# A change to a kernel

A Trainium2 kernel in raw Bass. Each change is traced through the code before it is run; then its result is given, and at the end why.

## The inputs

From the reference program:

~~~python
kernel_name = 'mk_adaln_d1_jaxref_r8_fc0b66'
~~~

The reference program's inputs, by name, type and shape:

~~~text
L0_attn_x: float32 [8, 1024, 128]
L0_attn_ln1_w: float32 [128]
L0_attn_ln1_b: float32 [128]
L0_attn_q_w: float32 [64, 128]
L0_attn_q_b: float32 [64]
L0_attn_k_w: float32 [64, 128]
L0_attn_k_b: float32 [64]
L0_attn_v_w: float32 [128, 128]
L0_attn_v_b: float32 [128]
L0_attn_o_w: float32 [128, 128]
L0_attn_o_b: float32 [128]
L0_attn_ln2_w: float32 [128]
L0_attn_ln2_b: float32 [128]
L0_attn_f1_w: float32 [512, 128]
L0_attn_f1_b: float32 [512]
L0_attn_f2_w: float32 [128, 512]
L0_attn_f2_b: float32 [128]
L0_ffn_gate_w: float32 [16, 128]
L0_ffn_gate_bias: float32 [16]
L0_ffn_w1: float32 [16, 64, 128]
L0_ffn_w2: float32 [16, 128, 64]
L0_ffn_w3: float32 [16, 64, 128]
L0_ffn_ws1: float32 [64, 128]
L0_ffn_ws2: float32 [128, 64]
L0_ffn_ws3: float32 [64, 128]
L0_c: float32 [8, 128]
L0_wmod: float32 [128, 768]
~~~

## The kernel

This version passes the check below. Parts that the changes do not touch are left out, as marked.

~~~python
from contextlib import ExitStack
import concourse.bass as bass
from concourse import mybir
F32 = mybir.dt.float32
F32R = mybir.dt.float32r
BF16 = mybir.dt.bfloat16
ALU = mybir.AluOpType
ACT = mybir.ActivationFunctionType
AX = mybir.AxisListType
P = 128
D = 128
F = 64
NSEQ = 8
STEPS = 8
TILES = 4
W = TILES * P
E = 16
NG = 4
UNITS = 8
ALLU = UNITS + 1
# ... lines 21 to 26 left out
MLP_SLOT = 6
LATE = 3
# ... lines 29 to 32 left out
ROW_SA, ROW_CA, ROW_GA = range(3)
def layer_kernel(nc, a):
    x_v = a["x"].rearrange("(q s t p) d -> q s p t d", q=2, s=STEPS, t=TILES)
    out_v = a["out"].rearrange("(q s t p) d -> q s p t d", q=2, s=STEPS, t=TILES)
    with ExitStack() as ctx:
        def sb(name, shape, dt=F32):
            return ctx.enter_context(nc.sbuf_tensor(name, shape, dt))
# ... lines 40 to 46 left out
        carry = sb("carry", [P, STEPS])
# ... lines 48 to 51 left out
        ob_row = sb("ob_row", [P, D])
# ... lines 53 to 57 left out
        modr = sb("modr", [P, 3, NSEQ, D])
# ... lines 59 to 61 left out
        vb_row = sb("vb_row", [P, D])
        f1bias = sb("f1bias", [P, FC])
        wqk = sb("wqk", [P, P])
        wv = sb("wv", [P, D])
# ... lines 66 to 68 left out
        w1_h = sb("w1_h", [P, ALLU, P], F32R)
        w1_l = sb("w1_l", [P, ALLU, P], F32R)
        w3_h = sb("w3_h", [P, UNITS, P], F32R)
        w3_l = sb("w3_l", [P, UNITS, P], F32R)
        w2 = sb("w2", [P, ALLU, P])
        xa = sb("xa", [P, 2, TILES, D])
        xb = sb("xb", [P, 2, TILES, D])
        u = sb("u", [P, 2, TILES, D])
        h = sb("h", [P, 2, TILES, D])
        hb = sb("hb", [P, 2, TILES, D])
        u1 = sb("u1", [P, 2, TILES, D])
        u1T = sb("u1T", [P, 2, W])
        rqk = sb("rqk", [P, 2, W])
        qT = sb("qT", [P, W])
        kT = sb("kT", [P, W])
        kt = sb("kt", [P, TILES, P])
        v1 = sb("v1", [P, 2, TILES, D + 1])
# ... lines 86 to 92 stand in the diff
        u2T_l = sb("u2T_l", [P, 2, W], F32R)
        gf = sb("gf", [P, GF, W])
        y2 = sb("y2", [P, 2, W])
        xg = sb("xg", [P, 2, TILES, D])
        X = sb("X", [P, 2, TILES, D])
        Xo = sb("Xo", [P, 2, TILES, D])
        h2T = sb("h2T", [P, 2, W])
        h2_h = sb("h2_h", [P, 2, W], F32R)
        h2_l = sb("h2_l", [P, 2, W], F32R)
# ... lines 102 to 122 left out
        gu = sb("gu", [P, LATE, W])
# ... lines 124 to 126 left out
        o = sb("o", [P, 2, TILES, D])
# ... lines 128 to 130 left out
        psA, psB, psC, psY = psAB[:, 0, :], psAB[:, 1, :], psCY[:, 0, :], psCY[:, 1, :]
        psR = ps("psR", [P, 2, W])
        psP = ps("psP", [P, 2, W])
        banks = [psA[:, :], psB[:, :], psC[:, :], psY[:, :], psR[:, 0, :], psR[:, 1, :], psP[:, 0, :], psP[:, 1, :]]
# ... lines 135 to 137 left out
            return (psAB if s == 0 and t % 2 else psP)[:, :, 0:P]
        def sums_of(s, t):
            return psCY if s == 0 and t % 2 else psR
# ... lines 141 to 147 stand in the diff
            return psP[:, q, :] if p else (psA, psB)[q][:, :]
        def qk_bank(p, q):
            return psP[:, q, :] if p > 1 else (psC[:, :], psY[:, :] if p else psR[:, 1, :])[q]
# ... lines 151 to 168 left out
        names = """u_ready h_ready hb_ready u1_ready u1T_ps u1T_ready qk_ps qk_relu qT_ready
            kT_ready v_ps v_ready kt_ps kt_ready sc_ps sc_ready num_ps den_ready rden_ready x1_ready state_sum
            state_ready u2_ready u2b_ready u2T_ps u2hi u2lo x1_gated xg_ready f1_ps gelu_done f2_ps y2_ready
            y2T_ps X_ready Xo_ready u3_ready u3b_ready u3T_ps h2_ready h2hi h2lo gate_ps tanh_done route comb_ready
            comb_ps w1_ps w3_ps silu_done gu_ready hid_ready w2_ps y_ready
            yT_ps out_ready""".split()
        S = {n: sem(n) for n in names}
        (u_ready, h_ready, hb_ready, u1_ready, u1T_ps, u1T_ready, qk_ps, qk_relu, qT_ready,
         kT_ready, v_ps, v_ready, kt_ps, kt_ready, sc_ps, sc_ready, num_ps, den_ready, rden_ready, x1_ready, state_sum,
         state_ready, u2_ready, u2b_ready, u2T_ps, u2hi, u2lo, x1_gated, xg_ready, f1_ps, gelu_done, f2_ps, y2_ready,
         y2T_ps, X_ready, Xo_ready, u3_ready, u3b_ready, u3T_ps, h2_ready, h2hi, h2lo, gate_ps, tanh_done, route, comb_ready,
         comb_ps, w1_ps, w3_ps, silu_done, gu_ready, hid_ready, w2_ps, y_ready,
# ... lines 181 to 188 left out
            iteration(STEPS - 1, None, None, None)
        row_order = sorted(range(NSEQ), key=lambda b: b % (NSEQ // 2))
        def seq(s, q):
# ... lines 192 to 210 stand in the diff
        raw_f1 = g
        raw_sh = hid
        raw_qk = wqk
# ... lines 214 to 221 left out
        SMALL = [(flat(wmod)[:, 0:6 * D], "wmod")]
        ATTN = [(vecs[:, :], "vecs"), (f1b[:, :], "f1b"), (raw_vw, "v_w"), (raw_owT, "o_wT"), (raw_qk[:, :], "qk_wT"), (ident[:, :], "ident"),
                (causal[:, :], "causal"), (carry[:, :], "carry"), (raw_f1[:, 0, :], "f1_wT"),
                (ob_row[:, :], "o_b_row"), (gb_row[:, :], "gate_b_row")]
        MOE = [(flat(raw_w1), "w1T"), (flat(raw_w3), "w3T"), (w2[:, 0:UNITS, :].rearrange("p a b -> p (a b)"), "w2T"),
               (raw_sh[:, 0, 0:P], "ws13T"), (w2[F:P, UNITS, :], "ws2T"), (f2[:, :, :].rearrange("p a b -> p (a b)"), "f2_wT"),
               (gate_w[:, :], "gate_wT"), (lower[:, :], "lower")]
        SPLITS = [(w[:, 0:UNITS, :].rearrange("p a b -> p (a b)"), l[:, 0:UNITS, :].rearrange("p a b -> p (a b)"), raw)
                  for w, l, raw in ((w1_h, w1_l, flat(raw_w1)), (w3_h, w3_l, flat(raw_w3)))]
        SPLITS += [(w1_h[:, UNITS, :], w1_l[:, UNITS, :], raw_sh[:, 0, 0:P])]
        block = ctx.enter_context(nc.Block())
        @block.sync
        def _(sp):
            def rows_of(view, q, s):
                return view[q, bass.ds(s, 1), :, :, :].rearrange("o p t d -> (o p) t d")
            def load_x(dst, loaded, s):
                for q in range(2):
                    sp.dma_start(dst[:, q, :, :], rows_of(x_v, q, s)).then_inc(loaded[q], 16)
            def get(places, done):
                for dst, name in places:
                    sp.dma_start(dst, a[name]).then_inc(done, 16)
            def spread(c, first, last):
                for i in range(first, last):
                    q, uu = i // UNITS, i % UNITS
                    if i >= RING:
                        sp.wait_ge(hid_ready, 2 * ALLU * c + position(c, 0, i - RING) + 1)
                    for k in range(2):
                        sp.dma_start(cbuf[F * k:F * k + F, i % RING, :],
                                     a["comb_rows"][2 * uu + k, q, :].partition_broadcast(F)).then_inc(cbuf_in[i % RING], 16)
            def comb_out(c):
                sp.wait_ge(combF_ready, c + 1)
                if c:
                    sp.wait_ge(hid_ready, 2 * ALLU * c - 1)
# ... lines 255 to 257 left out
            get([(cT[:, :], "cT")], cT_in)
            get(SMALL, small_in)
            load_x(xa, xa_in, 0)
            get(ATTN, attn_in)
            get(MOE, moe_in)
            sp.wait_ge(u_ready, 1)
            load_x(xa, xa_in, 1)
            def iteration(c, s, p, m):
# ... lines 266 to 273 left out
                if c is not None:
                    spread(c, 5, 2 * UNITS)
# ... lines 276 to 291 left out
        def _(pe):
            def product(out, w_h, w_l, x_h, x_l, start=True, stop=True):
                pe.matmul(out, w_h, x_h, start=start, stop=False)
                pe.matmul(out, w_l, x_h, start=False, stop=False)
                return pe.matmul(out, w_h, x_l, start=False, stop=stop)
# ... lines 297 to 299 left out
            for b in row_order:
                pe.matmul(banks[b][:, 0:3 * D], cspread[:, b // TILES, b % TILES, :], wm[:, 0:3 * D],
                          start=True, stop=True).then_inc(s_modr_ps, 1)
            pe.wait_ge(s_modr_cp, NSEQ - 2)
            for j in range(4):
                last = pe.matmul(psA[:, j * NSEQ:(j + 1) * NSEQ], wm[:, (2 + j) * D:(3 + j) * D], silu_c[:, :],
# ... lines 306 to 308 left out
            pe.matmul(psB[:, 0:D], raw_vw, raw_owT, start=True, stop=True)
            pe.matmul(psC[:, 0:1], raw_qk[:, :], vecs[:, LN1B:LN1B + 1], start=True, stop=True)
            for c in range(FC):
                last = pe.matmul(psC[:, 8 + c:9 + c], raw_f1[:, 0, c * P:(c + 1) * P], vecs[:, LN2B:LN2B + 1],
# ... lines 313 to 315 left out
            pe.matmul(psR[:, 0, 0:D], ln1b_sp, wvo, start=True, stop=False)
            pe.matmul(psR[:, 0, 0:D], vb_sp, raw_owT, start=False, stop=True).then_inc(s_vb_ps, 1)
# ... lines 318 to 326 left out
            def p_v(p, q):
                pe.wait_ge(u1T_ready, 2 * p + (q + 1 if p > 1 else 2))
                for t in range(TILES):
                    cols = slice(t * P, (t + 1) * P)
                    last = pe.matmul(v_bank(p, q)[:, cols], u1T[:, q, cols], wv[:, :], start=True, stop=True)
# ... lines 332 to 345 left out
            def a_scores(c, s, t):
# ... lines 347 to 352 left out
                elif s:
                    pe.wait_ge(sc_ready, TILES * s + t)
                elif t == 1:
# ... lines 356 to 358 left out
                cols = slice(t * P, (t + 1) * P)
                for q in range(2):
                    rows = slice(F * q, F * q + F)
                    last = pe.matmul(scores_of(s, t)[:, q, :], kT[rows, cols], qT[rows, cols], start=True, stop=True)
                last.then_inc(sc_ps, 1)
            def a_sums(s, t):
                nums, kv = nums_of(s, t), kv_of(s, t)
                if t == 0:
                    pe.wait_ge(v_ready, 2 * s + 2)
                    pe.wait_ge(state_ready, s + 1)
                    if not (isinstance(s, int) and s == 0):
                        pe.wait_ge(tanh_done, s)
# ... lines 371 to 381 stand in the diff
                    pe.matmul(nums[:, q, :], scT[:, t, q, :], v1[:, q, t, :], start=True, stop=False)
# ... lines 383 to 390 stand in the diff
                transposes(psR[:, q, :], un[:, q, :, :], u2T_ps)
            def a_f1(s, i):
                q, j = i // FC, i % FC
# ... lines 394 to 397 left out
                product((psA, psB)[i % 2][:, :], f1_h[:, j, :], f1_l[:, j, :], u2T_h[:, q, :],
                        u2T_l[:, q, :]).then_inc(f1_ps, 1)
            def a_f1_pair(c, s):
                pe.wait_ge(u2hi, 2 * s + 1)
                for j, bank in enumerate((psA, psB)):
# ... lines 403 to 409 stand in the diff
                for j, bank in enumerate((psA, psB)):
                    pe.matmul(bank[:, :], f1_h[:, j, :], u2T_l[:, 0, :], start=False, stop=True).then_inc(f1_ps, 1)
            def a_f2(s, i):
                q, j = i // FC, i % FC
                pe.wait_ge(gelu_done, 2 * FC * s + i + 1)
                pe.matmul(psR[:, q, :], f2[:, j, :], gf[:, i % GF, :], start=(j == 0), stop=(j == FC - 1)).then_inc(f2_ps, 1)
            def a_y2T(s, q):
                pe.wait_ge(y2_ready, 2 * s + q + 1)
                for t in range(TILES):
                    last = pe.transpose(psR[:, q, t * P:(t + 1) * P], y2[:, q, t * P:(t + 1) * P], ident[:, :])
                last.then_inc(y2T_ps, 1)
            def a_transpose3(s, q):
                pe.wait_ge(u3b_ready if q else u3_ready, s + 1)
                transposes(psR[:, q, :], un[:, q, :, :], u3T_ps)
            def a_gate(s):
                for k in range(8):
                    if k % TILES == 0:
                        pe.wait_ge(h2_ready, 2 * s + 1 + k // TILES)
                    last = pe.matmul(psR[:, 0, k * E:(k + 1) * E], h2T[:, k // TILES, (k % TILES) * P:(k % TILES + 1) * P],
                                     gate_w[:, :], start=True, stop=True)
                last.then_inc(gate_ps, 1)
            def a_comb(s):
                pe.wait_ge(comb_ready, s + 1)
                pe.transpose(psR[:, 0, 0:P], comb[:, :, :].rearrange("p e k -> p (e k)"), ident[:, :]).then_inc(comb_ps, 1)
            def c_up(c, n, s):
                q, uu = unit(c, n)
                if n % ALLU == 0:
# ... lines 437 to 461 stand in the diff
                if n == ALLU:
                    pe.wait_ge(y_ready, 2 * c + 1)
                if n == 0 and s is None:
                    pe.wait_ge(out_ready, 2 * c)
                rows = slice(0, P) if uu < UNITS else slice(F, P)
                pe.matmul(psY[:, :], w2[rows, uu, :], hid[rows, (2 * ALLU * c + n) % HIDS, :], start=(n % ALLU == 0),
                          stop=(n % ALLU == ALLU - 1)).then_inc(w2_ps, 1)
# ... lines 469 to 488 left out
            def iteration(c, s, p, m):
                for n in range(2 * ALLU + 2):
                    mlp = n == MLP_SLOT and s is not None
                    shared = unit(c, n)[1] == UNITS
                    if mlp:
# ... lines 494 to 496 left out
                        for i in range(2 * FC + 2):
                            if i == 0:
                                a_f1_pair(c, s)
                            elif 2 <= i < 2 * FC:
# ... lines 501 to 519 left out
                    if c is not None and 1 <= n < 2 * ALLU and not mlp:
# ... lines 521 to 549 left out
                    if p is not None and n == 2 * ALLU + 1:
# ... lines 551 to 571 left out
        def _(act):
            act.wait_ge(cT_in, 16)
            act.activation(silu_c[:, :], cT[:, :], ACT.Silu).then_inc(s_silu, 1)
            def normalise(dst, src, name, q):
                for t in range(TILES):
                    k = q * TILES + t
                    last = act.activation(dst[:, q, t, :], src[:, q, t, :], ACT.Identity, scale=rstd[name][:, k:k + 1],
# ... lines 579 to 582 left out
            def modulation_copies(first, last):
                for i in range(first, last):
                    b = row_order[i]
                    act.wait_ge(s_modr_ps, i + 1)
                    act.activation(modr[:, :, b, :], banks[b][:, 0:3 * D].rearrange("p (r d) -> p r d", r=3),
# ... lines 588 to 604 left out
            def p_kt(p):
                act.wait_ge(kt_ps, p + 1)
                act.activation(kt[:, :, :].rearrange("p t d -> p (t d)"), psP[:, 0, :], ACT.Copy).then_inc(kt_ready, 1)
# ... lines 608 to 613 left out
            def a_gelu(s, i):
# ... lines 615 to 617 left out
                act.activation(gf[:, i % GF, :], (psA, psB)[i % 2][:, :], ACT.Gelu,
                               bias=f1bias[:, i % FC:i % FC + 1]).then_inc(gelu_done, 1)
            def a_y2(s, q):
# ... lines 621 to 624 left out
                act.activation(y2[:, q, :], psR[:, q, :], ACT.Identity, scale=modc[:, GA, bass.ds(b, 1)],
                               bias=gaf2b[:, bass.ds(b, 1)]).then_inc(y2_ready, 1)
            def a_h2(s, q):
                act.wait_ge(u3T_ps, 2 * s + q + 1)
                b = seq(s, q)
                act.activation(h2T[:, q, :], psR[:, q, :], ACT.Identity, scale=modc[:, CB, bass.ds(b, 1)],
                               bias=modc[:, SB, bass.ds(b, 1)]).then_inc(h2_ready, 1)
            def a_h2hi(s, q):
                act.wait_ge(h2_ready, 2 * s + q + 1)
                act.activation(h2_h[:, q, :], h2T[:, q, :], ACT.Copy).then_inc(h2hi, 1)
            def a_tanh(s):
                act.wait_ge(gate_ps, s + 1)
                act.activation(th[:, :, :].rearrange("p k e -> p (k e)"), psR[:, 0, 0:8 * E], ACT.Tanh,
                               scale=0.5).then_inc(tanh_done, 1)
            def a_combF(s):
                act.wait_ge(comb_ps, s + 1)
                if s:
                    act.wait_ge(combD_in, 16 * s)
                act.activation(combF[:, :], psR[:, 0, 0:P], ACT.Copy).then_inc(combF_ready, 1)
# ... lines 644 to 657 stand in the diff
                               scale=modc[:, GB, bass.ds(seq(c, q), 1)]).then_inc(y_ready, 1)
            tables_of(ACT.Exp)
            modulation_copies(0, NSEQ)
# ... lines 661 to 672 left out
            def iteration(c, s, p, m):
                for n in range(2 * ALLU + 2):
                    if n == MLP_SLOT and s is not None:
# ... lines 676 to 682 left out
                    else:
                        if c is not None and n == ALLU + 2:
                            c_y(c, 0)
                        if c is not None and 1 <= n < 2 * ALLU:
# ... lines 687 to 713 left out
                    if c is not None and n == (2 if c == LAST else 1):
# ... lines 715 to 724 left out
        def _(pool):
# ... lines 726 to 729 left out
            def inv_std(name, s):
                pool.wait_ge(mv_done[name], s + 1)
                pool.tensor_tensor(ve[name][:, :], mv[name][:, :, 1], eps[:, :], ALU.add).then_inc(ve_done[name], 1)
                pool.tensor_tensor(negm[name][:, :], mv[name][:, :, 0], minus[:, :], ALU.mult).then_inc(negm_done[name], 1)
                pool.wait_ge(ve_done[name], s + 1)
                pool.tensor_tensor(rstd[name][:, :], ve[name][:, :], expo[:, :], ALU.pow).then_inc(rstd_done[name], 1)
                pool.wait_ge(negm_done[name], s + 1)
                pool.wait_ge(rstd_done[name], s + 1)
                pool.tensor_tensor(shift[name][:, :], negm[name][:, :], rstd[name][:, :], ALU.mult).then_inc(shift_done[name], 1)
            def modrow(r, s, q):
                row = modr[:, r, bass.ds(seq(s, q), 1), :]
                return row.to_broadcast([P, TILES, D])
            def p_hb(s, p, q):
                pool.wait_ge(h_ready, 2 * p + 2)
                if s is not None:
                    pool.wait_ge(x1_ready, TILES * s + TILES)
                pool.tensor_tensor(hb[:, q, :, :], h[:, q, :, :], wide(ob_row[:, :]), ALU.add).then_inc(hb_ready, 1)
            def a_gate_x1(s, q):
                pool.wait_ge(x1_ready, TILES * s + TILES)
                pool.tensor_tensor(xg[:, q, :, :], x1[:, q, :, :], modrow(ROW_GA, s, q), ALU.mult).then_inc(x1_gated, 1)
            def a_mix(s, q):
                pool.wait_ge(x1_gated, 2 * s + q + 1)
                pool.wait_ge(xb_in[q], 16 * s + 16)
                pool.tensor_tensor(xg[:, q, :, :], xg[:, q, :, :], xb[:, q, :, :], ALU.add).then_inc(xg_ready, 1)
            def a_h2lo(s, q):
                pool.wait_ge(h2hi, 2 * s + q + 1)
                pool.tensor_tensor(h2_l[:, q, :], h2T[:, q, :], h2_h[:, q, :].bitcast(F32), ALU.subtract).then_inc(h2lo, 1)
            inv_std("x", 0)
            inv_std("h", 0)
            pool.wait_ge(attn_in, 16 * len(ATTN))
            pool.wait_ge(u1_ready, 2)
            for q in range(2):
                p_hb(None, 0, q)
# ... lines 763 to 769 left out
            inv_std("x", 1)
            split_lo(1)
            def iteration(c, s, p, m):
                for n in range(2 * ALLU + 2):
                    if s is not None and n == 4:
                        inv_std("x1", s)
                    if s is not None and n == MLP_SLOT and c is not None:
                        pool.wait_ge(u2_ready, s + 1)
                    if p is not None and n == MLP_SLOT and c is not None:
                        p_hb(s, p, 0)
                        p_hb(s, p, 1)
                    if m is not None and n == MLP_SLOT and c is not None:
                        inv_std("x", m)
                        pool.wait_ge(h_ready, 2 * m + 2)
                    if s is not None and n == MLP_SLOT:
                        if c is None:
                            pool.wait_ge(u2_ready, 1)
# ... lines 787 to 792 stand in the diff
                            pool.wait_ge(s_modr, NSEQ // 2 + 1 + s // 2)
                        a_gate_x1(s, 0)
                        a_mix(s, 0)
# ... lines 796 to 811 stand in the diff
        def _(dve):
            link = [0]
            def chain(ins):
# ... lines 815 to 824 left out
            def normalise(dst, src, name, q):
                for t in range(TILES):
                    k = q * TILES + t
                    last = dve.tensor_scalar(dst[:, q, t, :], src[:, q, t, :], mv[name][:, k, 0:1],
                                             rstd[name][:, k:k + 1], ALU.subtract, ALU.mult)
                return last
            def m_stats(m, k):
                if k % TILES == 0:
                    dve.wait_ge(xa_in[k // TILES], 16 * m + 16)
# ... lines 834 to 842 stand in the diff
                                                        in1=modr[:, ROW_CA, seq(m, q), :], op0=ALU.subtract, op1=ALU.mult)
                    if m or q:
                        last.then_inc(u_ready, 1)
            def m_h(m, q):
                dve.wait_ge(rstd_done["x"], m + 1)
                if m:
                    dve.wait_ge(hb_ready, 2 * m)
                dve.wait_ge(u_ready, 2 * m + q if m else 1)
                for t in range(TILES):
                    k = q * TILES + t
                    last = dve.scalar_tensor_tensor(out=h[:, q, t, :], in0=u[:, q, t, :], scalar=rstd["x"][:, k:k + 1],
                                                    in1=modr[:, ROW_SA, seq(m, q), :], op0=ALU.mult, op1=ALU.add)
                last.then_inc(h_ready, 1)
            def p_stats(p, q):
                dve.wait_ge(h_ready, 2 * p + q + 1)
                for t in range(TILES):
                    last = bn("h", h[:, q, t, :], q * TILES + t)
                if q:
                    last.then_inc(st_done["h"], 1)
                    aggregate("h", p)
# ... lines 863 to 868 left out
            def p_v(p, q):
                dve.wait_ge(v_ps, 2 * p + q + 1)
                dve.tensor_tensor(v1[:, q, :, 0:D], v_bank(p, q).rearrange("p (t d) -> p t d", t=TILES),
                                  wide(vb_row[:, :]), ALU.add).then_inc(v_ready, 1)
            def p_elu_half(q, k):
                dve.wait_ge(qk_relu, q + 1)
                own, rows = slice(F * q, F * q + F), slice(F * k, F * k + F)
                dve.scalar_tensor_tensor(out=(qT, kT)[k][own, :], in0=eqk[q][rows, :], scalar=1.0, in1=rqk[rows, q, :],
                                         op0=ALU.min, op1=ALU.add).then_inc(kT_ready if k else qT_ready, 1)
            def p_elu(p, q):
# ... lines 879 to 881 left out
                own = slice(F * q, F * q + F)
                for k, dst in enumerate((qT, kT)):
                    rows = slice(F * k, F * k + F)
                    dve.scalar_tensor_tensor(out=dst[own, :], in0=eqk[q][rows, :], scalar=1.0, in1=rqk[rows, q, :],
                                             op0=ALU.min, op1=ALU.add).then_inc(kT_ready if k else qT_ready, 1)
# ... lines 887 to 892 stand in the diff
                if t == 0:
                    dve.wait_ge(hb_ready, 2 * s + 2)
                    dve.wait_ge(state_ready, s + 1)
# ... lines 896 to 903 stand in the diff
                dve.wait_ge(rden_ready, n)
                for q in range(2):
# ... lines 906 to 915 stand in the diff
                    last = bn("x1", x1[:, q, t, :], q * TILES + t)
                if t == TILES - 1:
                    last.then_inc(st_done["x1"], 1)
# ... lines 919 to 921 left out
            def a_u2hi(s, q):
                dve.wait_ge(u2T_ps, 2 * s + q + 1)
                dve.tensor_copy(u2T_h[:, q, :], psR[:, q, :]).then_inc(u2hi, 1)
            def a_u2lo(s, q):
                dve.wait_ge(u2hi, 2 * s + q + 1)
                dve.tensor_tensor(u2T_l[:, q, :], psR[:, q, :], u2T_h[:, q, :].bitcast(F32), ALU.subtract).then_inc(u2lo, 1)
            def a_X(s, q):
# ... lines 929 to 934 left out
                dve.tensor_tensor(X[:, q, :, :], psR[:, q, :].rearrange("p (t d) -> p t d", t=TILES), xg[:, q, :, :],
                                  ALU.add).then_inc(X_ready, 1)
# ... lines 937 to 945 left out
            def a_route(s, link):
# ... lines 947 to 958 left out
                if link == 0:
                    dve.tensor_scalar(score[:, :, :], th[:, :, :], 0.5, 0.5, ALU.mult, ALU.add)
                    last = dve.scalar_tensor_tensor(out=biased[:, :, :], in0=th[:, :, :], scalar=0.5, in1=wide(gb_row[:, :], 8),
                                                    op0=ALU.mult, op1=ALU.add)
                elif link == 1:
                    last = dve.tensor_reduce(gmax[:, :], biased[:, :, :].rearrange("p k (g e) -> p (k g) e", g=NG), AX.X, ALU.max)
                elif link == 2:
                    dve.tensor_tensor(gt[:, :, :, :], other, own, ALU.is_gt)
                    last = dve.tensor_tensor(ge[:, :, :, :], other, own, ALU.is_ge)
                elif link == 3:
                    last = dve.tensor_tensor(ge_f, ge_f, low, ALU.mult)
                elif link == 4:
                    last = dve.tensor_tensor(gt_f, gt_f, ge_f, ALU.max)
                elif link == 5:
                    last = dve.tensor_reduce(rank[:, :], gt[:, :, :, :].rearrange("p k g e -> p (k g) e"), AX.X, ALU.add)
                elif link == 6:
                    last = dve.tensor_scalar(penalty[:, :, :].rearrange("p k g -> p (k g)"), rank[:, :], 1.5, MASKED,
                                             ALU.is_ge, ALU.mult)
                elif link == 7:
                    pen = penalty[:, :, :].unsqueeze(3).to_broadcast([P, 8, NG, E // NG])
                    last = dve.tensor_tensor(cand[:, :, 0:E].rearrange("p k (g e) -> p k g e", g=NG),
                                             biased[:, :, :].rearrange("p k (g e) -> p k g e", g=NG), pen, ALU.add)
                elif link == 8:
                    for k in range(8):
                        last = dve.max(top[:, k, :], cand[:, k, 0:E])
                elif link == 9:
                    last = dve.memset(top[:, :, 4:8], SENTINEL)
                elif link == 10:
                    for k in range(8):
                        last = dve.match_replace(marked[:, k, :], top[:, k, :], cand[:, k, :], CHOSEN)
                else:
                    dve.scalar_tensor_tensor(out=comb[:, :, :].rearrange("p e k -> p k e"), in0=marked[:, :, 0:E], scalar=CHOSEN / 2,
                                             in1=score[:, :, :], op0=ALU.is_ge, op1=ALU.mult).then_inc(comb_ready, 1)
                    return
                last.then_inc(route, 1)
            def ring_wait(c, q, uu):
                i = UNITS * q + uu
                dve.wait_ge(cbuf_in[i % RING], 2 * 16 * (2 * c + i // RING + 1))
            def hid_of(c, n):
                g_n = 2 * ALLU * c + n
                if g_n >= HIDS:
                    dve.wait_ge(w2_ps, g_n - HIDS + 1)
                return hid[:, g_n % HIDS, :]
            def c_gu(c, n):
                q, uu = unit(c, n)
# ... lines 1004 to 1016 stand in the diff
            def c_hidden(c, n):
# ... lines 1018 to 1031 stand in the diff
                if isinstance(c, int) and c > 0:
                    dve.wait_ge(stored[q], 16 * c)
                dve.tensor_tensor(o[:, q, :, :], yT_of(q).rearrange("p (t d) -> p t d", t=TILES), Xo[:, q, :, :],
                                  ALU.add).then_inc(out_ready, 1)
            def sign_of(v, sign):
                chain(dve.tensor_scalar(sign, v, 0.0, 2.0, ALU.is_ge, ALU.mult))
                chain(dve.tensor_scalar(sign, sign, 1.0, None, ALU.subtract))
            def clamp(v, sign):
                chain(dve.tensor_tensor(v, v, sign, ALU.mult))
# ... lines 1041 to 1047 stand in the diff
            for k in range(8):
                m_stats(0, k)
            aggregate("x", 0)
            def modulation_rows(pair):
                dve.wait_ge(s_modr_cp, 2 * pair + 2)
                for b in row_order[2 * pair:2 * pair + 2]:
                    last = dve.tensor_scalar(modr[:, ROW_CA, b, :], modr[:, ROW_CA, b, :], 1.0, None, ALU.add)
# ... lines 1055 to 1057 left out
            m_u(0)
            for q in range(2):
                m_h(0, q)
            for q in range(2):
                p_stats(0, q)
            dve.wait_ge(attn_in, 16 * len(ATTN))
            dve.wait_ge(s_fold_ps, 1)
            chain(dve.tensor_copy(wvo, psB[:, 0:D]))
# ... lines 1066 to 1068 left out
            dve.tensor_tensor(bqk[:, :], psC[:, 0:1], vecs[:, QKB:QKB + 1], ALU.add)
            dve.tensor_tensor(f1bias[:, :], psC[:, 8:8 + FC], f1b[:, :], ALU.add)
            dve.tensor_copy(modc[:, :, :], psA[:, 0:4 * NSEQ].rearrange("p (j b) -> p j b", j=4))
            dve.tensor_scalar(wqk[:, :], wqk[:, :], vecs[:, LN1W:LN1W + 1], None, ALU.mult).then_inc(s_weights, 1)
# ... lines 1073 to 1077 left out
            chain(dve.tensor_copy(vb_row[:, :], psR[:, 0, 0:D]))
            dve.tensor_scalar(wv[:, :], wvo, vecs[:, LN1W:LN1W + 1], None, ALU.mult).then_inc(s_weights, 1)
            sign_rows = h2T[:, :, :].rearrange("p a (b d) -> p (a b) d", d=D)
            def gate_rows(r):
                rows, signs = modr[:, ROW_GA, r::NSEQ // 2, :], sign_rows[:, r::NSEQ // 2, :]
                sign_of(rows, signs)
                clamp(rows, signs).then_inc(s_modr, 1)
            gate_rows(0)
            dve.tensor_scalar(gb_row[:, :], gb_row[:, :], 0.5, None, ALU.add)
            chain(dve.tensor_scalar(modc[:, CB, :], modc[:, CB, :], 1.0, None, ALU.add))
# ... lines 1088 to 1090 left out
            dve.tensor_scalar(gaf2b[:, :], modc[:, GA, :], vecs[:, F2B:F2B + 1], None, ALU.mult)
# ... lines 1092 to 1103 left out
            def split_f1(part):
                hi, lo = f1_h[:, :, :].rearrange("p a b -> p (a b)"), f1_l[:, :, :].rearrange("p a b -> p (a b)")
                if part == 0:
                    chain(dve.tensor_scalar(raw_f1[:, 0, :], raw_f1[:, 0, :], vecs[:, LN2W:LN2W + 1], None, ALU.mult))
                elif part == 1:
# ... lines 1109 to 1112 left out
            def iteration(c, s, p, m):
                for n in range(2 * ALLU + 2):
                    if n == MLP_SLOT and s is not None:
                        if c is None:
                            for q in range(2):
                                m_h(p, q)
                            p_stats(p, 0)
                            p_stats(p, 1)
                        if m is not None:
# ... lines 1122 to 1125 left out
                            if c is not None:
                                aggregate("x", m)
                                m_u(m)
                        if c is not None and c % 2 == 0 and s < LAST:
                            gate_rows(c // 2 + 1)
# ... lines 1131 to 1143 stand in the diff
                        a_stats3(s, 1)
                    if s is not None and n == 9:
                        aggregate("X", s)
                    if s is not None and 1 <= n < TILES - 1 and c is not None:
                        a_mask(s, n + 1)
                    if links:
                        a_route(s, links.pop(0))
# ... lines 1151 to 1157 stand in the diff
                    if m is not None and n == MLP_SLOT and c is None:
                        aggregate("x", m)
                    if s is not None and n < TILES:
                        a_x1(s, n)
                        a_x1stats(s, n)
                        if n == TILES - 1:
                            aggregate("x1", s)
                        if n < TILES - 1 and c is None:
# ... lines 1166 to 1175 stand in the diff
                    if s is not None and n == 4:
                        a_norm2(s)
                    if s is not None and n == 5:
# ... lines 1179 to 1182 left out
                        a_stats3(s, 0)
                        a_X(s, 1)
                    if p is not None and n == 11 and c is not None:
# ... lines 1186 to 1192 stand in the diff
                        p_elu(p, 0)
# ... lines 1194 to 1214 stand in the diff
def kernel(**inputs):
    import numpy as np
    import concourse.bacc as bacc
    from concourse.bass_utils import run_bass_kernel_spmd
    def get(name):
        return np.asarray(inputs["L0_" + name])
    qT, kT = get("attn_q_w").T, get("attn_k_w").T
    vecs = [get("attn_ln1_w"), get("attn_ln1_b"), get("attn_ln2_w"), get("attn_ln2_b"),
            np.concatenate([get("attn_q_b"), get("attn_k_b")]), get("attn_v_b"), get("attn_f2_b")]
    chunks = lambda wT: wT.reshape(-1, P, wT.shape[1]).transpose(1, 0, 2).reshape(P, -1)
    w2 = get("ffn_w2").transpose(0, 2, 1).reshape(E * F, D)
    index = np.arange(P)
    group = np.arange(NG)
    arrays = {
        "x": get("attn_x").reshape(-1, D),
        "cT": get("c").T, "wmod": get("wmod"), "vecs": np.stack(vecs, axis=1),
        "f1b": get("attn_f1_b").reshape(FC, P).T,
        "v_w": get("attn_v_w"), "o_wT": get("attn_o_w").T,
        "qk_wT": np.concatenate([qT, kT], axis=1),
        "f1_wT": get("attn_f1_w").T, "f2_wT": chunks(get("attn_f2_w").T),
        "o_b": get("attn_o_b"), "gate_b": get("ffn_gate_bias"), "gate_wT": get("ffn_gate_w").T,
        "w1T": get("ffn_w1").reshape(E * F, D).T, "w3T": get("ffn_w3").reshape(E * F, D).T,
        "w2T": chunks(w2),
        "ws13T": np.concatenate([get("ffn_ws1").T, get("ffn_ws3").T], axis=1), "ws2T": get("ffn_ws2").T,
# ... lines 1239 to 1241 left out
        "carry": np.tile((np.arange(STEPS) % 2 == 0).astype(np.float32), (P, 1)),
# ... lines 1243 to 1254 left out
~~~

## The check

Each version is built for the chip and then run in the instruction-level simulator with its race detector on. The run must end, and the outputs must be finite and agree with the reference within bounds. A version can fail by a data race, a semaphore race, a deadlock, NaN or inf, wrong values, a read of memory that it has not written, or a refusal by the build. The simulator fills memory that was never written with NaN and refuses most reads of bytes that still belong to an earlier tile.

## Change 1, to the kernel above

~~~diff
--- before.py
+++ after.py
@@ -86,7 +86,7 @@
         scT = sb("scT", [P, TILES, 2, P])
         den = sb("den", [P, 2, 2])
         rden = sb("rden", [P, 2, 2])
-        state = sb("state", [P, D + 1])
+        state = sb("state", [P, 2, D + 1])
         x1 = sb("x1", [P, 2, TILES, D])
         un = sb("un", [P, 2, TILES, D])
         u2T_h = sb("u2T_h", [P, 2, W], F32R)
@@ -141,7 +141,7 @@
         def nums_of(s, t):
             return sums_of(s, t)[:, :, 0:D + 1]
         def kv_of(s, t):
-            return sums_of(s, t)[:, 0, D + 4:2 * D + 5]
+            return sums_of(s, t)[:, :, D + 4:2 * D + 5]
         def u1T_bank(p, q):
             return psP[:, q, :] if p else (psA, psB)[q][:, :]
         def v_bank(p, q):
@@ -192,19 +192,31 @@
             return s // 2 + NSEQ // 2 * q
         LAST = STEPS - 1
         def unit(c, n):
-            if c == LAST and n >= ALLU:
-                return 1, (n - ALLU - 1) % ALLU
+            if c == LAST:
+                return n // ALLU, (n % ALLU - 1) % ALLU
             return n // ALLU, n % ALLU
         def position(c, q, uu):
-            return uu if q == 0 else ALLU + uu + (c == LAST)
+            return ALLU * q + uu + (c == LAST)
+        def expert_ahead(c, n):
+            count = 2 * ALLU * c + n
+            while unit(*(divmod(count - 1, 2 * ALLU)))[1] == UNITS:
+                count -= 1
+            return count
+        def late(q, uu):
+            return q == 0 and uu < LATE
         def down_units(c, n):
             if c == LAST and n < MLP_SLOT:
-                return {4: (0, 1), 5: (2, 3)}.get(n, ())
+                return {2: (0,), 4: (1,), 5: (2, 3)}.get(n, ())
             if n < MLP_SLOT:
                 return {3: (0,), 4: (1, 2), 5: (3,)}.get(n, ())
+            if c != LAST and n <= MLP_SLOT + 1:
+                return (4, 5) if n == MLP_SLOT else ()
             return (n - 2,)
-        def shared_bank(c, q):
-            return psR[:, q, :] if c == LAST else psC[:, :]
+        def w3_bank(n):
+            return psC if n % 2 else psB
+        def freed(c, n):
+            count = 2 * ALLU * c + n - 1
+            return (gu_ready, LATE * c + unit(c, n - 2)[1] + 1) if n >= 2 and late(*unit(c, n - 2)) else (hid_ready, count)
         def wide(row, n=TILES):
             return row.unsqueeze(1).to_broadcast([P, n, row.shape[-1]])
         raw_w1, raw_w3 = X, Xo
@@ -371,11 +383,10 @@
                         pe.wait_ge(combF_ready, s)
                 elif s:
                     pe.wait_ge(x1_ready, TILES * s + t)
+                    pe.wait_ge(state_sum, TILES * s + t)
                 elif t >= 2:
                     pe.wait_ge(x1_ready, t - 1)
-                for q in range(2):
-                    rows = slice(F * q, F * q + F)
-                    pe.matmul(kv[rows, :], kt[:, t, rows], v1[:, q, t, :], start=True, stop=True)
+                    pe.wait_ge(state_sum, t - 1)
                 pe.wait_ge(sc_ready, TILES * s + t + 1)
                 cols = slice(t * P, (t + 1) * P)
                 for q in range(2):
@@ -383,8 +394,9 @@
                 if t:
                     pe.wait_ge(state_sum, TILES * s + t)
                 for q in range(2):
-                    rows = slice(F * q, F * q + F)
-                    last = pe.matmul(nums[:, q, :], qT[rows, cols], state[rows, :], start=False, stop=True)
+                    pe.matmul(nums[:, q, :], qT[:, cols], state[:, q, :], start=False, stop=True)
+                for q in range(2):
+                    last = pe.matmul(kv[:, q, :], kt[:, t, :], v1[:, q, t, :], start=True, stop=True)
                 last.then_inc(num_ps, 1)
             def a_transpose2(s, q):
                 pe.wait_ge(u2b_ready if q else u2_ready, s + 1)
@@ -403,7 +415,7 @@
                     if c is not None and j == 0:
                         pe.wait_ge(silu_done, 2 * ALLU * c + MLP_SLOT)
                     if c is not None and j == 1:
-                        pe.wait_ge(hid_ready, 2 * ALLU * c + MLP_SLOT)
+                        pe.wait_ge(hid_ready, 2 * ALLU * c + MLP_SLOT - 1)
                     pe.matmul(bank[:, :], f1_h[:, j, :], u2T_h[:, 0, :], start=True, stop=False)
                     pe.matmul(bank[:, :], f1_l[:, j, :], u2T_h[:, 0, :], start=False, stop=False)
                 pe.wait_ge(u2lo, 2 * s + 1)
@@ -437,25 +449,22 @@
                     pe.wait_ge(h2hi, 2 * c + q + 1)
                     pe.wait_ge(h2lo, 2 * c + q + 1)
                 if uu == UNITS:
-                    if c != LAST:
-                        pe.wait_ge(hid_ready, 2 * ALLU * c + n)
-                    product(shared_bank(c, q), w1_h[:, uu, :], w1_l[:, uu, :], h2_h[:, q, :], h2_l[:, q, :]).then_inc(w1_ps, 1)
+                    pe.wait_ge(*freed(c, n))
+                    product(w3_bank(n)[:, :], w1_h[:, uu, :], w1_l[:, uu, :], h2_h[:, q, :], h2_l[:, q, :]).then_inc(w1_ps, 1)
                     return
                 first = isinstance(c, int) and c == 0 and n == 0
                 if first:
                     pe.wait_ge(gelu_done, 2 * FC)
                 else:
-                    pe.wait_ge(silu_done, 2 * ALLU * c + n - (uu == 0) - (uu == 0 and n == ALLU + 1))
+                    pe.wait_ge(silu_done, expert_ahead(c, n))
                 if n == MLP_SLOT and s is not None:
                     pe.wait_ge(gelu_done, 2 * FC * s + 2 * FC - 1)
                 product(psA[:, :], w1_h[:, uu, :], w1_l[:, uu, :], h2_h[:, q, :], h2_l[:, q, :]).then_inc(w1_ps, 1)
-                if not first and q == 0 and 1 <= uu <= LATE:
-                    pe.wait_ge(gu_ready, LATE * c + uu)
-                elif not first:
-                    pe.wait_ge(hid_ready, 2 * ALLU * c + n - (uu == 0) - (uu == 0 and n == ALLU + 1))
+                if not first:
+                    pe.wait_ge(*freed(c, n))
                 if n == MLP_SLOT and s is not None:
                     pe.wait_ge(gelu_done, 2 * FC * s + 2 * FC)
-                product(psB[:, :], w3_h[:, uu, :], w3_l[:, uu, :], h2_h[:, q, :], h2_l[:, q, :]).then_inc(w3_ps, 1)
+                product(w3_bank(n)[:, :], w3_h[:, uu, :], w3_l[:, uu, :], h2_h[:, q, :], h2_l[:, q, :]).then_inc(w3_ps, 1)
             def c_down(c, n, s):
                 q, uu = unit(c, n)
                 pe.wait_ge(hid_ready, 2 * ALLU * c + n + 1)
@@ -644,14 +653,15 @@
             def c_silu(c, n):
                 q, uu = unit(c, n)
                 act.wait_ge(w1_ps, 2 * ALLU * c + n + 1)
-                if 2 <= n < LATE + 2:
-                    act.wait_ge(gu_ready, LATE * c + n - 1)
+                back = unit(c, n - 2) if n >= 2 else (1, UNITS)
+                if late(*back):
+                    act.wait_ge(gu_ready, LATE * c + back[1] + 1)
                 elif c or n >= 2:
                     act.wait_ge(hid_ready, 2 * ALLU * c + n - 1)
                 if uu < UNITS:
                     act.activation(g[:, n % 2, :], psA[:, :], ACT.Silu).then_inc(silu_done, 1)
                 else:
-                    act.activation(g[F:P, n % 2, :], shared_bank(c, q)[0:F, :], ACT.Silu).then_inc(silu_done, 1)
+                    act.activation(g[F:P, n % 2, :], w3_bank(n)[0:F, :], ACT.Silu).then_inc(silu_done, 1)
             def c_y(c, q):
                 act.wait_ge(w2_ps, 2 * ALLU * c + ALLU * q + ALLU)
                 act.activation(y[:, :], psY[:, :], ACT.Copy,
@@ -787,6 +797,8 @@
                             for k in range(2, len(SPLITS)):
                                 split_lo(k)
                             pool.wait_ge(s_wlo, len(SPLITS))
+                            p_hb(s, p, 0)
+                            p_hb(s, p, 1)
                             inv_std("h", 1)
                             pool.wait_ge(u1_ready, 4)
                         if s % 2 == 0:
@@ -796,16 +808,16 @@
                         a_gate_x1(s, 1)
                         a_mix(s, 1)
                         if c is None:
-                            p_hb(s, p, 0)
-                            p_hb(s, p, 1)
                             inv_std("x", m)
                     if s is not None and n == 9:
                         inv_std("X", s)
+                        if m is not None and c is not None:
+                            inv_std("h", m)
                     if s is not None and n == 16:
                         a_h2lo(s, 0)
                     if c is not None and n == (3 if c == LAST else 1):
                         a_h2lo(c, 1)
-                if m is not None:
+                if m is not None and c is None:
                     inv_std("h", m)
             iterations(iteration)
         @block.vector
@@ -834,9 +846,9 @@
                 last = bn("x", xa[:, k // TILES, k % TILES, :], k)
                 if k == 7:
                     last.then_inc(st_done["x"], 1)
-            def m_u(m, halves=(0, 1)):
+            def m_u(m):
                 dve.wait_ge(mv_done["x"], m + 1)
-                for q in halves:
+                for q in range(2):
                     for t in range(TILES):
                         k = q * TILES + t
                         last = dve.scalar_tensor_tensor(out=u[:, q, t, :], in0=xa[:, q, t, :], scalar=mv["x"][:, k, 0:1],
@@ -887,6 +899,11 @@
             def a_mask(s, t):
                 dve.wait_ge(sc_ps, TILES * s + t + 1)
                 dve.tensor_tensor(scT[:, t, :, :], scores_of(s, t), wide(causal[:, :], 2), ALU.mult).then_inc(sc_ready, 1)
+            def add_state(kv):
+                for q in range(2):
+                    rows = slice(F * q, F * q + F)
+                    last = dve.tensor_tensor(state[rows, q, :], state[rows, q, :], kv[rows, q, :], ALU.add)
+                return last
             def a_x1(s, t):
                 n = TILES * s + t + 1
                 nums, kv = nums_of(s, t), kv_of(s, t)
@@ -896,8 +913,6 @@
                 dve.wait_ge(num_ps, n)
                 if t:
                     dve.wait_ge(state_sum, n - 1)
-                if t < TILES - 1:
-                    dve.tensor_tensor(state[:, :], state[:, :], kv, ALU.add).then_inc(state_sum, 1)
                 dve.tensor_scalar(den[:, t % 2, :], nums[:, :, D], ATTN_EPS, None, ALU.add).then_inc(den_ready, 1)
                 dve.wait_ge(den_ready, n)
                 dve.reciprocal(rden[:, t % 2, :], den[:, t % 2, :]).then_inc(rden_ready, 1)
@@ -906,10 +921,12 @@
                     last = dve.scalar_tensor_tensor(out=x1[:, q, t, :], in0=nums[:, q, 0:D], scalar=rden[:, t % 2, q:q + 1],
                                                     in1=hb[:, q, t, :], op0=ALU.mult, op1=ALU.add)
                 last.then_inc(x1_ready, 1)
-                if t == TILES - 1:
-                    dve.tensor_tensor(state[:, :], state[:, :], kv, ALU.add).then_inc(state_sum, 1)
+                if t < TILES - 1:
+                    add_state(kv).then_inc(state_sum, 1)
+                else:
+                    add_state(kv).then_inc(state_sum, 1)
                     dve.wait_ge(state_sum, n)
-                    dve.tensor_scalar(state[:, :], state[:, :], carry[:, bass.ds(s, 1)], None, ALU.mult).then_inc(state_ready, 1)
+                    dve.tensor_scalar(state[:, :, :], state[:, :, :], carry[:, bass.ds(s, 1)], None, ALU.mult).then_inc(state_ready, 1)
             def a_x1stats(s, t):
                 dve.wait_ge(x1_ready, TILES * s + t + 1)
                 for q in range(2):
@@ -1004,13 +1021,13 @@
                 dve.wait_ge(silu_done, 2 * ALLU * c + n + 1)
                 if uu == UNITS:
                     dst = hid_of(c, n)
-                    dve.tensor_tensor(dst[F:P, :], shared_bank(c, q)[F:P, :], g[F:P, n % 2, :], ALU.mult).then_inc(hid_ready, 1)
+                    dve.tensor_tensor(dst[F:P, :], w3_bank(n)[F:P, :], g[F:P, n % 2, :], ALU.mult).then_inc(hid_ready, 1)
                     return
                 if 2 * ALLU * c + n >= LATE:
                     dve.wait_ge(hid_ready, 2 * ALLU * c + n - LATE + 1)
-                if n < LATE:
+                if late(q, uu):
                     dve.wait_ge(w3_ps, 2 * UNITS * c + uu + 1)
-                    dve.tensor_tensor(gu[:, n % LATE, :], psB[:, :], g[:, n % 2, :], ALU.mult).then_inc(gu_ready, 1)
+                    dve.tensor_tensor(gu[:, n % LATE, :], w3_bank(n)[:, :], g[:, n % 2, :], ALU.mult).then_inc(gu_ready, 1)
                 else:
                     ring_wait(c, q, uu)
                     dve.tensor_tensor(gu[:, n % LATE, :], g[:, n % 2, :], cbuf[:, (UNITS * q + uu) % RING, :], ALU.mult).then_inc(gc_ready, 1)
@@ -1018,14 +1035,14 @@
                 q, uu = unit(c, n)
                 if uu == UNITS:
                     return
-                if n < LATE:
-                    dve.wait_ge(gu_ready, LATE * c + n + 1)
+                if late(q, uu):
+                    dve.wait_ge(gu_ready, LATE * c + uu + 1)
                     ring_wait(c, q, uu)
                     dve.tensor_tensor(hid_of(c, n), gu[:, n % LATE, :], cbuf[:, uu, :], ALU.mult).then_inc(hid_ready, 1)
                     return
                 dve.wait_ge(gc_ready, (2 * UNITS - LATE) * c + UNITS * q + uu - LATE + 1)
                 dve.wait_ge(w3_ps, 2 * UNITS * c + UNITS * q + uu + 1)
-                dve.tensor_tensor(hid_of(c, n), psB[:, :], gu[:, n % LATE, :], ALU.mult).then_inc(hid_ready, 1)
+                dve.tensor_tensor(hid_of(c, n), w3_bank(n)[:, :], gu[:, n % LATE, :], ALU.mult).then_inc(hid_ready, 1)
             def c_out(c, q):
                 dve.wait_ge(yT_ps, 2 * c + q + 1)
                 dve.wait_ge(Xo_ready, 16 * c + 16)
@@ -1041,7 +1058,7 @@
                 return dve.scalar_tensor_tensor(out=v, in0=v, scalar=0.25, in1=sign, op0=ALU.max, op1=ALU.mult)
             dve.memset(v1[:, :, :, D:D + 1], 1.0)
             dve.memset(cand[:, :, E:E + 4], SENTINEL)
-            dve.memset(state[:, :], 0.0).then_inc(state_ready, 1)
+            dve.memset(state[:, :, :], 0.0).then_inc(state_ready, 1)
             dve.wait_ge(s_silu, 1)
             dve.tensor_copy(flat(cspread).rearrange("p (b m) -> p b m", b=NSEQ),
                             silu_c[:, :].unsqueeze(2).to_broadcast([P, NSEQ, P])).then_inc(s_cb, 1)
@@ -1131,13 +1148,15 @@
                         if c is not None and m is not None:
                             m_h(m, 0)
                             m_h(m, 1)
+                            p_stats(m, 0)
+                            p_stats(m, 1)
                     links = list(range(*route_slots.get(n, (0, 0)))) if s is not None else []
                     if n == 2 * ALLU - 1:
                         while len(links) > 1:
                             a_route(s, links.pop(0))
-                    if c is not None and n == LATE:
-                        c_hidden(c, 1)
-                        c_hidden(c, 2)
+                    if c is not None and n == (LATE if c != LAST else LATE + 1):
+                        c_hidden(c, n - 2)
+                        c_hidden(c, n - 1)
                     if c is not None and 1 <= n < 2 * ALLU:
                         c_gu(c, n)
                     if s is not None and n == 8:
@@ -1151,7 +1170,7 @@
                     if s is not None and n == 5:
                         a_u2hi(s, 0)
                         a_u2lo(s, 0)
-                    if c is not None and LATE <= n < 2 * ALLU:
+                    if c is not None and (LATE if c != LAST else LATE + 1) <= n < 2 * ALLU:
                         c_hidden(c, n)
                     for link in links:
                         a_route(s, link)
@@ -1166,10 +1185,8 @@
                             split_f1(n)
                         if n == TILES - 1 and c is None:
                             m_u(p)
-                    if c is not None and n == LATE - 1:
-                        c_hidden(c, 0)
-                    if c is None and n == MLP_SLOT:
-                        m_u(m, (0,))
+                    if c is not None and n == (LATE - 1 if c != LAST else LATE):
+                        c_hidden(c, n - LATE + 1)
                     if p is not None and n == 4 and c is not None:
                         p_v(p, 0)
                         p_v(p, 1)
@@ -1186,7 +1203,7 @@
                         p_elu(p, 0)
                         p_elu(p, 1)
                     if c is None and n == 9:
-                        m_u(m, (1,))
+                        m_u(m)
                     if s is not None and n == 10:
                         a_norm3(s)
                     if c is None and n == 11:
@@ -1194,21 +1211,19 @@
                         p_elu(p, 1)
                         p_v(p, 0)
                         p_v(p, 1)
+                        m_h(m, 0)
                     if c is not None and n == 12:
                         c_out(c, 0)
-                    if c is None and n == 17:
-                        m_h(m, 0)
-                        m_h(m, 1)
-                    if m is not None and n == 17:
-                        p_stats(m, 0)
                     if p is not None and n == 18:
                         a_mask(p, 0)
                     if s is not None and n == 18:
                         c_gu(s, 0)
-                    if m is not None and n == 18:
-                        p_stats(m, 1)
                 if p is not None:
                     a_mask(p, 1)
+                if m is not None and c is None:
+                    m_h(m, 1)
+                    p_stats(m, 0)
+                    p_stats(m, 1)
                 if c is not None:
                     c_out(c, 1)
             iterations(iteration)
~~~

### Trace

1. Hunks in order.
- `state` becomes [P, 2, D+1]; `kv_of` spans both banks, columns 132 to 260.
- `unit`, `position` and `down_units` change: at LAST the shared unit comes first in each half. `expert_ahead`, `late`, `w3_bank` (psB even n, psC odd n) and `freed` are new; `shared_bank` goes.
- `a_sums`: kv matmuls move after the state matmuls, with full 128-row operands; new `state_sum` waits.
- `a_f1_pair`: the `hid_ready` wait drops by one.
- `c_up`, `c_silu`, `c_gu`, `c_hidden` use the new banks and waits.
- Pool: `p_hb` moves up in the c None trip; `inv_std("h", m)` moves to n == 9.
- Vector: `m_u` in one piece; `add_state` after x1; state memset and carry widened; `p_stats(m, ·)` and `m_h(m, ·)` moved; `c_hidden` slots shifted by one at LAST.

2. Attention algebra. kv[:, q, :] is kt[:, t, :].T @ v1[:, q, t, :], 128 rows. `add_state` takes only rows F*q to F*q+F into state[rows, q, :]. The other half of each plane starts at 0.0 by the memset and only gets multiplied by carry, so it stays 0. `qT[:, cols]` against `state[:, q, :]` then adds zeros for the foreign half. Values equal the old ones. Columns end at 261 of 512, inside one bank.

3. Accumulation bits. Does the later kv `start=True` spoil nums? By the Trainium skill's PSUM page, first_mm clears bits over bank and quadrants, not data. Each nums group is already finished by its `start=False` matmul when kv is issued, and the next t restarts with `start=True`. No harm.

4. Order around kv and state. For s=1, t=1 PE waits x1_ready 5 and state_sum 5; state_sum 5 comes from add_state at n = 4*1+0+1 = 5, after both kv banks were read. For s=0, t=2 (psR again) the waits are x1_ready 1 and state_sum 1, the reads of t=0. For t=0 of s, `state_ready` s+1 follows the last add. DVE writes state only after num_ps n, carried by the last kv matmul; matmuls complete in program order, so the state reads are done. In add_state only the second op increments; VectorE is strict FIFO, and the t=3 carry multiply waits state_sum n, which also separates it from the first op. One PSUM and one SBUF input, same quadrant per op. Closed.

5. Do step values stay Python ints, since `expert_ahead` uses divmod and a while loop? `gate_rows(c // 2 + 1)` feeds a slice start and `s % 2 == 0` branches, so these are ints.

6. psA reuse. c=3, n=0: count 54; unit(2,17) is shared, so 53: the silu of n=16. n=9: 63 goes to 62, the silu of n=7. LAST=7, n=1: count 127; unit(7,0) shared gives 126; unit(6,17) shared gives 125, the silu of unit(6,16). n=10: 136 goes to 135, n=8. Each is the last psA reader.

7. psB/psC reuse. A bank's previous user is n-2; 18 slots are even, so parity holds across steps. Middle c=3, n=8 (shared, psB): hid_ready 61, which is n=6 done. n=10: 63, n=8 done. c=4, n=1: hid_ready 72, c=3's n=17 done. Late ones: n=2 waits gu_ready 3c+1, and that gu op is the psB reader for n=0. LAST: n=2 waits hid_ready 127 (shared n=0 done); n=3, 4, 5 wait gu_ready 22, 23, 24; n=6 waits 131. All match.

8. First psC use, c=0, n=1: `freed` gives hid_ready 0, no guard. psC was last `qk_bank(1,0)` in the c None trip. The printed guard is silu_done 1 before the w1 product of the same call; DVE's c_gu and masks for step 1 come after p_elu, which waits qk_relu. PE's full waits for the scores of step 1 are left out, but ScalarE is strict FIFO and that silu is issued in a later slot than the qk evacuation. Nothing printed contradicts it.

9. MLP slot. psA: silu_done 18c+6. psB: hid_ready 18c+5 is n=4, the last even one, while n=5 sits in psC. n=6 returns to psB behind gelu_done 2FC*s+2FC. Correct.

10. LAST's vector order. c_gu(7,0) at n=18 writes the shared hid, hid_ready 127. gu slots n=1,2,3 are 1,2,0. n=3 ends with c_hidden(1); n=4 starts with c_hidden(2), c_hidden(3), then c_gu(4), which needs hid_ready 128 (n=1). c_hidden(4) follows. The order of increments is 1,2,3,4, as counted. n=9 is done by c_gu, and c_hidden returns. `position` gives uu+1 and 9+uu+1, agreeing with n. gc_ready and w3_ps count experts only, in the same order. ACT: n=2 falls to hid_ready 127, n=3 to gu_ready 22. No cycle.

11. Down units at c != LAST: 0 at 3, 1 and 2 at 4, 3 at 5, 4 and 5 at 6, none at 7, then 6 at 8. Each unit appears once, if the left-out MLP block walks down_units as the old (4,) suggests. LAST: 0, 1, (2,3), then 4 at 6. `w2_ps` stays in order; `start` falls on n%9 == 0, now the shared unit with rows F:P, legal.

12. Moved p_hb in the c None trip (p=1, m=2). Formerly hb_ready 4 followed `wait_ge(u1_ready, 4)`, so it also protected VectorE's read of h. Now it does not. Can m_h(2,0) at n=11 overwrite h[:,0] early? On DVE it follows p_v(1,·), which waits v_ps; PE's p_v waits u1T_ready 4, and u1T comes from u1. So the reads of h are over. m_h(2,1) is later still. p_hb itself waits h_ready 4 and x1_ready 4, both set by DVE without needing it. m_h(2,0) needs rstd x at 3: Pool's inv_std("x", 2) follows u1_ready 4, which DVE itself raises in slot 6, after p_stats(1). No cycle. u_ready 4 comes from m_u at n=9.

13. inv_std("h", m) at n=9 rewrites rstd and shift that ACT used for p. It waits mv_done h m+1, raised by p_stats(m, 1) at slot 6, after DVE's p_v(p) at n=4 and hence after u1(p). Closed. In the c None trip it stays at the end, behind u1_ready 4.

14. `yT_of` is left out. `c_out(c, 0)` at n=12 reads it while psC is now live at odd n, where formerly psC was idle from n=8 to n=17. If that transpose lay in psC the bank would collide; no printed line puts it there, and it cannot be settled from the page.

15. SBUF grows by 516 bytes per partition in `state`; small.

16. Weighing: counts, banks and orders agree on every printed line. The riskiest new access is w3 in psC at odd n; `pe.wait_ge(*freed(c, n))` closes it against its own readers. The residual doubt is the unseen bank of yT and the first use at c=0. Forecast: it should pass.

Verdict before the run: it passes the check (chance of passing: 70 in 100).

### Result

The version passed the check. It also gave the right result on a Trainium2 chip.

## Why change 1 passed

A near version failed with a data race:

~~~text
PsumBankConflict: PSUM bank conflict (core 0): PE WRITE(psR) and the earlier DVE READ(psR) both use PSUM bank 4, partitions 0-31, and nothing orders them: the earlier instruction is DVE instruction #314 and engine PE is only synchronized with DVE instructions through #313.
Prior Instruction I-5446 : DVE TensorTensor out=[dt.float32@state_set:[[258, 64], [1, 129]]] in=[dt.float32@state_set:[[258, 64], [1, 129]], dt.float32@psR_set+132:[[1024, 64], [1, 129]]] op=AluOpType.add 
[cut]
~~~

From that version to this one:

~~~diff
--- before.py
+++ after.py
@@ -384,6 +384,8 @@
                 elif s:
                     pe.wait_ge(x1_ready, TILES * s + t)
+                    pe.wait_ge(state_sum, TILES * s + t)
                 elif t >= 2:
                     pe.wait_ge(x1_ready, t - 1)
+                    pe.wait_ge(state_sum, t - 1)
                 pe.wait_ge(sc_ready, TILES * s + t + 1)
                 cols = slice(t * P, (t + 1) * P)
@@ -1210,5 +1212,5 @@
                         p_v(p, 0)
                         p_v(p, 1)
-                        m_h(m, 1)
+                        m_h(m, 0)
                     if c is not None and n == 12:
                         c_out(c, 0)
~~~

The add now follows the x1 ops: `add_state(kv)` comes after `last.then_inc(x1_ready, 1)`. It reads kv at column 132 of the same two banks that hold nums, so `x1_ready` no longer says the banks are free. In the old kernel the add for t < 3 stood before x1 on the strict-FIFO VectorE queue, so `x1_ready` covered it. Against the sums of the next step, the t = 3 add was covered by `state_ready`, as it still is.

One of the two new lines keeps the new order safe: `pe.wait_ge(state_sum, TILES * s + t)`; the other, at s = 0, `pe.wait_ge(state_sum, t - 1)`, repeats what the `state_sum` wait before the state matmuls of the previous t already gave. At s = 1, t = 1 the count is 5; at s = 0, t = 2 it is 1, the add of t = 0, the previous psR user.

The near version lacked both. Its message names the read, `psR_set+132` into state, on 64 partitions: the q = 0 op of `add_state`. PE was synchronized only through #313, likely the last x1 op. The PE write is likely the `start=True` nums matmul, which is issued before the later `state_sum` wait; the message does not give s or t. The deciding rule comes from the PSUM skill page and the message alike: two engines on one bank and quadrant must be ordered; the page adds that disjoint columns collide too.

The trace in hindsight. Step 4 decided it: it paired the new `state_sum` waits with the kv reads, and its counts (5 at s = 1, t = 1; 1 at s = 0, t = 2) recount correctly. Step 16 ranked w3 in psC as the riskiest access, while the near version broke at the kv read of step 4. Step 8 rested on left-out qk lines and queue order, step 11 on the left-out MLP block, step 14 on the unseen `yT_of`. The pass settles these doubts for the checker; the correct chip output does not show each ordering there.

To carry over. When a PSUM read is moved behind the semaphore increment that used to release its bank, check that the next TensorE write into that bank waits on an increment at or after the moved read, before its first matmul.
